# A change to a kernel

A Trainium2 kernel in Tile for eight cores. Each change is traced through the code before it is run; then its result is given, and at the end why.

## The reference

~~~python
import numpy as np
import jax
import jax.numpy as jnp
def _softmax(x, axis=-1):
    return jax.nn.softmax(x, axis=axis)
def _gelu(x):
    return jax.nn.gelu(x, approximate=True)
def _silu(x):
    return jax.nn.silu(x)
def _sigmoid(x):
    return jax.nn.sigmoid(x)
def _layernorm(x, axis=-1, eps=1e-05):
    m = jnp.mean(x, axis=axis, keepdims=True)
    v = jnp.var(x, axis=axis, keepdims=True)
    return (x - m) / jnp.sqrt(v + eps)
def _scatter_add(tgt, idx, src, axis=0):
    return tgt.at[idx].add(src)
def _segment_sum(src, seg, n):
    return jax.ops.segment_sum(src, seg, n)
kernel_name = 'mk_cond_resid_d2_seqx_r2_79a8fd'
def setup_float32(seed: int=0):
    np.random.seed(seed)
    _w = jnp.asarray
    def _rec_inputs():
        import jax
        import jax.numpy as jnp
        _rk = jax.random.key(0)
        x = -0.000125 + 0.9999 * jax.random.normal(jax.random.fold_in(_rk, 1), (32, 512, 512), jnp.float32)
        _lenS = 512 - jax.random.randint(jax.random.fold_in(_rk, 7), (32,), 0, max(1, 512 // 4) + 1, jnp.int32)
        _lenS2 = 512 - jax.random.randint(jax.random.fold_in(_rk, 8), (32,), 0, max(1, 512 // 4) + 1, jnp.int32)
        cond_1024 = 0.00513981 + 1.0024 * jax.random.normal(jax.random.fold_in(_rk, 11), (32, 512), jnp.float32)
        return (x, cond_1024)
    x, cond_1024 = _rec_inputs()
    def _L0_cond_setup():
        import jax, jax.numpy as jnp
        import numpy as np
        IN_FEATURES = 512
        OUT_FEATURES = 512
        BATCH = 32
        SEQ = 512
        EPS = 1e-08
        key = jax.random.key(0)
        k1, k2, k3 = jax.random.split(key, 3)
        Efou = jax.random.normal(k1, (BATCH, SEQ, IN_FEATURES), dtype=jnp.float32)
        y = jax.random.normal(k2, (BATCH, IN_FEATURES), dtype=jnp.float32)
        weight = jax.random.normal(k3, (IN_FEATURES, OUT_FEATURES), dtype=jnp.float32)
        return {'Efou': Efou, 'y': y, 'weight': weight}
    _L0_cond_all = _L0_cond_setup()
    _L0_cond_in = {k: v for k, v in _L0_cond_all.items() if k in ('weight',)}
    del _L0_cond_all
    def _L1_cond_setup():
        import jax, jax.numpy as jnp
        import numpy as np
        import math
        N, T, D, H = (128, 256, 512, 512)
        key = jax.random.key(0)
        k1, k2, k3, k4 = jax.random.split(key, 4)
        x = jax.random.normal(k1, (N, T, D), dtype=jnp.float32)
        h0 = jax.random.normal(k2, (N, H), dtype=jnp.float32)
        Wx = jax.random.normal(k3, (D, H), dtype=jnp.float32) / math.sqrt(D)
        Wh = jax.random.normal(k4, (H, H), dtype=jnp.float32) / math.sqrt(H)
        b = jnp.zeros((H,), dtype=jnp.float32)
        return {'x': x, 'h0': h0, 'Wx': Wx, 'Wh': Wh, 'b': b}
    _L1_cond_all = _L1_cond_setup()
    _L1_cond_in = {k: v for k, v in _L1_cond_all.items() if k in ('Wx', 'Wh', 'b')}
    del _L1_cond_all
    return {'x': x, 'cond_1024': cond_1024, 'L0_cond_weight': _L0_cond_in['weight'], 'L1_cond_Wx': _L1_cond_in['Wx'], 'L1_cond_Wh': _L1_cond_in['Wh'], 'L1_cond_b': _L1_cond_in['b']}
def reference_float32(x, cond_1024, L0_cond_weight, L1_cond_Wx, L1_cond_Wh, L1_cond_b):
    import jax
    import jax.numpy as jnp
    def _L0_cond_ref(Efou, y, weight):
        import jax, jax.numpy as jnp
        import numpy as np
        IN_FEATURES = 512
        OUT_FEATURES = 512
        BATCH = 32
        SEQ = 512
        EPS = 1e-08
        scale = 1.0 / np.sqrt(np.float32(weight.shape[0]))
        ys = y * scale
        d = jax.lax.rsqrt(jnp.einsum('bi,io->bo', ys * ys, weight * weight) + EPS)
        out = jnp.einsum('bsi,io->bso', Efou * ys[:, None, :], weight) * d[:, None, :]
        return out
    def _L1_cond_ref(x, h0, Wx, Wh, b):
        import jax, jax.numpy as jnp
        import numpy as np
        import math
        N, T, D, H = (128, 256, 512, 512)
        xw = jnp.einsum('ntd,dh->nth', x, Wx) + b
        def step(h_prev, xw_t):
            h_next = jnp.tanh(xw_t + h_prev @ Wh)
            return (h_next, h_next)
        _, hs = jax.lax.scan(step, h0, jnp.swapaxes(xw, 0, 1))
        return jnp.swapaxes(hs, 0, 1)
    x = x + _L0_cond_ref(x, cond_1024, L0_cond_weight)
    x = x + _L1_cond_ref(x, cond_1024, L1_cond_Wx, L1_cond_Wh, L1_cond_b)
    return x
_drawn_inputs = setup_float32
def setup_float32(seed=0):
    import zlib
    import numpy as np
    out = dict(_drawn_inputs(seed))
    spreads = {'L1_cond_b': (0.0, 0.1)}
    factors = {}
    for name, (base, spread) in spreads.items():
        noise = np.random.default_rng([zlib.crc32(name.encode()), seed]).standard_normal(out[name].shape)
        drawn = base * np.exp(spread * noise) if base else spread * noise
        out[name] = jnp.asarray(drawn.astype(out[name].dtype))
    for name, factor in factors.items():
        out[name] = (out[name] * factor).astype(out[name].dtype)
    return out
def setup_inputs():
    return {k: jnp.asarray(v).astype(jnp.bfloat16) for k, v in setup_float32(0).items()}
def reference(**inputs):
    out = reference_float32(**{k: v.astype(jnp.float32) for k, v in inputs.items()})
    return jax.tree.map(lambda v: v.astype(jnp.bfloat16), out)
~~~

## The kernel

This version passes the check below.

~~~python
from collections import deque
from contextlib import ExitStack
from concourse import bass, mybir
from concourse.masks import make_identity
from concourse.replica_groups import get_cc_xor_peer_info
BF = mybir.dt.bfloat16
F32 = mybir.dt.float32
ACT = mybir.ActivationFunctionType
OP = mybir.AluOpType
ENG = mybir.EngineType
D = 512
KT = 4
NB = 4
S = 512
C = 12
J = 3
L = 43
M = 16
N0 = 2 * M
N = J * M
OFF = N - N0
WARM = 14
T0 = L - WARM
V = WARM + L
G = 4
NBLK = S * NB // 128
RING = 24 * N
LATE = 12
TOL = 2.0**-7
def input_shard_spec():
    return {
        "x": (("core_a", "core_b", "hbm"), None, None),
        "cond_1024": (("core_a", "core_b", "hbm"), None),
    }
def kernel(tc, ins, outs):
    nc = tc.nc
    x, cond = ins["x"], ins["cond_1024"]
    w_in, wx_in, wh_in, b_in = (
        ins["L0_cond_weight"],
        ins["L1_cond_Wx"],
        ins["L1_cond_Wh"],
        ins["L1_cond_b"],
    )
    out = outs[0]
    es = ExitStack()
    const = es.enter_context(tc.tile_pool(name="const", bufs=1))
    xtp = es.enter_context(tc.tile_pool(name="xtp", bufs=4))
    hp = es.enter_context(tc.tile_pool(name="hp", bufs=3))
    ps_t = es.enter_context(tc.tile_pool(name="ps_t", bufs=2, space=bass.MemoryType.PSUM))
    ps_d = es.enter_context(tc.tile_pool(name="ps_d", bufs=2, space=bass.MemoryType.PSUM))
    ps_z = es.enter_context(tc.tile_pool(name="ps_z", bufs=2, space=bass.MemoryType.PSUM))
    def width(t):
        return N0 if t == 0 else N
    def col(t):
        return 0 if t == 0 else N0 + N * (t - 1)
    def pieces(a, b):
        for t in range(L):
            lo, hi = max(col(t), a), min(col(t) + width(t), b)
            if lo < hi:
                yield t, lo, (t == 0) + (lo - col(t)) // M, (hi - lo) // M
    A0 = col(T0)
    A1 = A0 + (96 if A0 % 128 == 96 else 128)
    BA, BZ = A1 // 128, A0 // 128
    ranges = [(A0, A1), (A1, 128 * BA + 128)]
    ranges += [(128 * i, 128 * i + 128) for i in list(range(BA + 1, NBLK)) + list(range(BZ))]
    ranges += [(128 * BZ, A0)]
    recv = const.tile([128, 8, NBLK, D], BF, name="recv")
    xv = x[:, :, :].rearrange("b s d -> (b s) d").rearrange("(m s) d -> m s d", m=M)
    x_first = const.tile([A1 - A0, D], BF, name="x_first")
    def x_rows(a, b):
        if a == A0:
            return x_first[: b - a, :]
        return recv[a % 128 : a % 128 + b - a, 0, a // 128, :]
    def load_x(engs, a, b):
        for eng, (t, at, j, n) in zip(engs, pieces(a, b)):
            first = L * j - 1 + t
            eng.dma_start(
                out=x_first[at - a : at - a + M * n, :]
                if a == A0
                else recv[at % 128 : at % 128 + M * n, 0, at // 128, :],
                in_=xv[:, first : first + L * (n - 1) + 1 : L, :].rearrange("m j d -> j m d"),
            )
    def load_w(eng, t, src, k0, k1):
        eng.dma_start(
            out=t[:, k0:k1, :], in_=src[128 * k0 : 128 * k1, :].rearrange("(k p) o -> p k o", p=128)
        )
    y_sb = const.tile([NB, D], BF, name="y_sb")
    w_sb = const.tile([128, KT, D], BF, name="w_sb")
    wx_sb = const.tile([128, KT, D], BF, name="wx_sb")
    wh_sb = const.tile([128, KT, D], BF, name="wh_sb")
    bT = const.tile([128, KT], BF, name="bT")
    sp = [nc.sync] * 4
    nc.scalar.dma_start(out=y_sb[:], in_=cond[:, :])
    load_w(nc.sync, w_sb, w_in, 0, 2)
    load_w(nc.sync, w_sb, w_in, 2, 4)
    load_x([nc.scalar] + sp, *ranges[0])
    nc.gpsimd.dma_start(out=bT[:], in_=b_in[:].rearrange("(k p) -> p k", p=128))
    load_x(sp, *ranges[1])
    load_x(sp, *ranges[2])
    load_w(nc.sync, wh_sb, wh_in, 0, 4)
    load_x(sp, *ranges[3])
    for span in ranges[4:]:
        load_x(sp, *span)
    ident = const.tile([128, 128], BF, name="ident")
    make_identity(nc, ident[:])
    def new_z():
        return [ps_z.tile([128, G, 2, 64], F32, name=f"z{f}", tag=f"z{f}") for f in range(2)]
    junk = const.tile([128, 512], BF, name="junk")
    nc.vector.memset(junk[:], 0.0)
    warm_in = const.tile([128, 1], F32, name="warm_in")
    nc.vector.memset(warm_in[:], 1.0)
    def fill(bank, n, cols=512):
        for i in range(n):
            nc.tensor.matmul(
                bank[:].rearrange("p s o n -> p (s o n)")[:, :cols],
                lhsT=junk[:, :128],
                rhs=junk[:, :cols],
                start=True,
                stop=True,
            )
    manual = tc.manual_schedule(engines={ENG.PE, ENG.Activation, ENG.DVE})
    manual.__enter__()
    banks = [bank for _ in range(2) for bank in new_z()]
    for bank, n in zip(banks, (1, 1, 1, 2)):
        fill(bank, n)
    warm_act = const.tile([128, 1], F32, name="warm_act")
    nc.scalar.activation(warm_act[:], warm_in[:], ACT.Sqrt)
    load_w(nc.scalar, wx_sb, wx_in, 0, 4)
    w2 = const.tile([128, KT, D], BF, name="w2")
    yT_ps = ps_t.tile([128, KT, NB], BF, name="yT_ps", tag="tr")
    yT = const.tile([128, KT, NB], F32, name="yT")
    y2T = const.tile([128, KT, NB], BF, name="y2T")
    d_ps = ps_d.tile([128, KT, NB], F32, name="d_ps", tag="dm")
    dT = const.tile([128, KT, NB], F32, name="dT")
    dR = const.tile([128, KT, NB], F32, name="dR")
    yx = const.tile([128, KT, 128], BF, name="yx")
    dx = const.tile([128, KT, M], F32, name="dx")
    def spread(dst, src):
        nc.vector.tensor_copy(
            dst[:, :, :M].rearrange("p k (b m) -> p k b m", b=NB),
            src[:].unsqueeze(3).to_broadcast([128, KT, NB, M // NB]),
        )
    for k in range(KT):
        nc.tensor.transpose(yT_ps[:, k, :], y_sb[:, 128 * k : 128 * k + 128], ident[:NB, :NB])
    fill(banks[2], 1)
    fill(banks[3], 2)
    nc.vector.tensor_mul(w2[:, 0], w_sb[:, 0], w_sb[:, 0])
    nc.scalar.square(w2[:, 1], w_sb[:, 1])
    nc.vector.tensor_copy(yT[:], yT_ps[:])
    nc.vector.tensor_mul(y2T[:], yT[:], yT[:])
    nc.vector.tensor_mul(w2[:, 2], w_sb[:, 2], w_sb[:, 2])
    nc.scalar.square(w2[:, 3], w_sb[:, 3])
    spread(yx, yT)
    nc.vector.tensor_copy(
        yx[:, :, M:].rearrange("p k (i m) -> p k i m", m=M),
        yx[:, :, :M].unsqueeze(2).to_broadcast([128, KT, 128 // M - 1, M]),
    )
    end = const.tile([128, KT, N], BF, name="end")
    head = const.tile([128, KT, N], BF, name="head")
    ring = const.tile([128, KT, RING], BF, name="ring")
    def spans(ap):
        return ap.rearrange("p k (b m) -> p k b m", b=NB)
    nc.vector.tensor_copy(spans(head[:, :, :M])[:, :, :, 0], yT[:])
    def in_ring(t):
        at = (col(t) + OFF) % RING
        return ring[:, :, at : at + width(t)]
    x_tiles = {}
    copies = deque()
    def t_unit(a, b):
        n = b - a
        xT, xs = (xtp.tile([128, KT, 128], BF, name=name)[:, :, :n] for name in ("xT", "xs"))
        x_tiles[a] = xT, xs
        tr = ps_t.tile([128, KT, 128], BF, name="tr", tag="tr")[:, :, :n]
        at = 0 if a == A0 else a % 128
        for k in range(KT):
            nc.tensor.transpose(
                tr[:, k, :],
                x_rows(a, b)[:, 128 * k : 128 * k + 128],
                ident[at : at + n, at : at + n],
            )
        nc.vector.tensor_mul(xs, tr, yx[:, :, :n])
        copies.append((xT, tr))
    def copy_x(copy):
        while copies:
            copy(*copies.popleft())
    x1T = const.tile([128, KT, S * NB], BF, name="x1T")
    pending = []
    def d_unit(a, b, i):
        n = b - a
        xT, xs = x_tiles[a]
        oo = slice(2 * i, 2 * i + 2)
        bank = ps_d.tile([128, 2, 128], F32, name="dm", tag="dm")[:, :, :n]
        for o in range(2):
            for k in range(KT):
                nc.tensor.matmul(
                    bank[:, o],
                    lhsT=w_sb[:, k, 128 * (2 * i + o) : 128 * (2 * i + o) + 128],
                    rhs=xs[:, k],
                    start=(k == 0),
                    stop=(k == KT - 1),
                )
        md = xtp.tile([128, 2, 128], F32, name="md", tag="md")[:, :, :n]
        nc.vector.tensor_mul(
            md.rearrange("p o (i m) -> p o i m", m=M),
            bank.rearrange("p o (i m) -> p o i m", m=M),
            dx[:, oo].unsqueeze(2).to_broadcast([128, 2, n // M, M]),
        )
        if pending:
            pending.pop()()
        eng = nc.gpsimd if (a == A0 and i == 0) or a == A1 else nc.vector
        pending.append(lambda: eng.tensor_add(x1T[:, oo, a:b], md, xT[:, oo]))
        if i == 1:
            pending.pop()()
    xwT = const.tile([128, 2, WARM, 2, N], F32, name="xwT")
    zs = {}
    def chunk_step(v):
        return v + T0 if v < WARM else v - WARM
    def seed(g, f, first, z=None):
        if f == 0:
            zs[g] = z or new_z()
        z = zs[g][f]
        lo, hi = G * g, min(G * g + G, V)
        fresh = min(max(V - WARM, lo), hi)
        if fresh > lo:
            nc.scalar.copy(
                z[:, : fresh - lo, :, :N],
                bT[:, 2 * f : 2 * f + 2]
                .unsqueeze(1)
                .unsqueeze(3)
                .to_broadcast([128, fresh - lo, 2, N]),
            )
        if hi > fresh:
            nc.scalar.copy(
                z[:, fresh - lo : hi - lo, :, :N],
                xwT[:, f, fresh - L : hi - L],
            )
    def x_unit(vs, f):
        v = vs[0]
        z = zs[v // G][f][:, v % G : v % G + len(vs)]
        steps = [chunk_step(u) for u in vs]
        runs = [(0, steps)] if steps[0] > 0 else [(i, [t]) for i, t in enumerate(steps)]
        for i, ts in runs:
            n, at = width(ts[0]), col(ts[0])
            for o in range(2):
                for k in range(KT):
                    nc.tensor.matmul(
                        z[:, i : i + len(ts), o, :n],
                        lhsT=wx_sb[:, k, 128 * (2 * f + o) : 128 * (2 * f + o) + 128],
                        rhs=x1T[:, k, at : at + len(ts) * n].rearrange("p (s n) -> p s n", n=n),
                        start=False,
                        stop=(k == KT - 1),
                        skip_group_check=True,
                    )
        if v < WARM:
            copy = nc.vector.tensor_copy if f == 0 else nc.scalar.copy
            copy(xwT[:, f, v : v + len(vs)], z[:, :, :, :N])
    def x_pairs(lo):
        return [
            [v for v in (j, j + 1) if v < V - WARM] for j in range(lo, V - WARM, 2)
        ]
    work = []
    todo = deque(ranges)
    ready = 0
    for vs in x_pairs(0):
        v = vs[0]
        while ready < sum(width(chunk_step(u)) for u in range(vs[-1] + 1)):
            a, b = todo.popleft()
            ready += b - a
            n = (b - a) / 128
            r = ranges.index((a, b))
            due = (-8, -4.9, -4.8)[r] if r < 3 else v - (8 if (a, b) == ranges[-1] else 8)
            work.append((due, -99, 0.27 * n, lambda a=a, b=b: t_unit(a, b), 1))
            for i in range(2):
                due = (-6, -4.5, -2)[r] + i if r < 3 else v - (5 if (a, b) == ranges[-1] else 6) + i
                work.append((due, -99, 0.53 * n, lambda a=a, b=b, i=i: d_unit(a, b, i), 1))
        for f in range(2):
            early = (v // G - 1) * G + 1 + f
            due = (-4.7 + 0.7 * f, 1)[v // 2] if v < 4 else v - 3 + f * (v % G == 0)
            if v > V - WARM - 8:
                early, due = v - 2 + f, v - 1
            place = 0 if v < WARM and v % G else 2
            work.append((due, early, 0.39, lambda vs=vs, f=f: x_unit(vs, f), place))
    work.sort(key=lambda unit: (unit[0], unit[4]))
    work = deque(work)
    def run(v, late=None):
        done = 0
        share = sum(unit[2] for unit in work) / max(V - WARM - 3 - v, 1)
        if late:
            late()
        while work:
            i = next((i for i, unit in enumerate(work) if unit[1] <= v), None)
            if i is None or (work[0][0] > v and done + work[i][2] / 2 > share):
                break
            i = 0 if work[0][0] <= v else i
            done += work[i][2]
            unit = work[i]
            del work[i]
            unit[3]()
    warm_h = None
    def step(v):
        nonlocal warm_h
        t = chunk_step(v)
        n = N if v < WARM else width(t)
        if v < WARM:
            prev = warm_h
            warm_h = end if v == WARM - 1 else hp.tile([128, KT, N], BF, name="h", tag="h")
            dst = warm_h[:]
        else:
            prev = (end[:, :, :N0], head)[t] if t < 2 else in_ring(t - 1)
            dst = head[:, :, OFF:] if t == 0 else in_ring(t)
        z = zs[v // G]
        if prev is not None:
            for f in range(2):
                for k in range(KT):
                    for o in range(2):
                        nc.tensor.matmul(
                            z[f][:, v % G, o, :n],
                            lhsT=wh_sb[:, k, 256 * f + 128 * o : 256 * f + 128 * o + 128],
                            rhs=prev[:, k],
                            start=False,
                            stop=(k == KT - 1),
                            skip_group_check=True,
                        )
        for f in range(2):
            nc.scalar.activation(
                dst[:, 2 * f : 2 * f + 2, :], z[f][:, v % G, :, :n], ACT.Tanh
            )
    def add_h(blk):
        sm = hp.tile([128, KT, 128], BF, name="sm", tag="sm")
        at = 0
        while at < 128:
            r = (128 * blk + OFF + at) % RING
            n = min(128 - at, RING - r)
            nc.vector.tensor_add(
                sm[:, :, at : at + n],
                ring[:, :, r : r + n],
                x1T[:, :, 128 * blk + at : 128 * blk + at + n],
            )
            at += n
        return sm
    def put_rows(blk, sm):
        po = ps_t.tile([128, D], BF, name="po", tag="tr")
        for k in range(KT):
            nc.tensor.transpose(po[:, 128 * k : 128 * k + 128], sm[:, k, :], ident[:])
        nc.vector.tensor_copy(recv[:, 0, blk, :], po[:])
    df = xtp.tile([128, KT, N], F32, name="df", tag="df", bufs=1)
    def sweeps(first):
        late = None
        v0 = 0 if first else WARM
        pairs = deque(x_pairs(WARM))
        def add_x(g):
            while pairs and pairs[0][0] // G <= g:
                vs = pairs.popleft()
                for f in range(2):
                    x_unit(vs, f)
        if not first:
            for f in range(2):
                seed(v0 // G, f, first)
            add_x(v0 // G)
        seeds = []
        for v in range(v0, V):
            if v > 0:
                step(v)
            rows = None
            t = chunk_step(v)
            if v >= WARM:
                if t == 0:
                    nc.vector.tensor_copy(
                        spans(head[:, :, :M])[:, :, :, 1:],
                        spans(end[:, :, N - M :])[:, :, :, : M // NB - 1],
                    )
                    nc.vector.tensor_copy(in_ring(t), head[:, :, OFF:])
                if (col(t) + width(t)) // 128 > col(t) // 128:
                    blk = (col(t) + width(t)) // 128 - 1
                    rows = lambda blk=blk, sm=add_h(blk): put_rows(blk, sm)
            copy_x(nc.scalar.copy)
            if (v % G == 0 or v == v0) and (v // G + 1) * G < V:
                seeds = [0, 1]
            if seeds:
                seed(v // G + 1, seeds.pop(0), first)
                if seeds and not first:
                    seed(v // G + 1, seeds.pop(0), first)
                if not first:
                    add_x(v // G + 1)
            if first:
                run(v, late)
            elif late:
                late()
            late = rows
        late()
        if first:
            nc.vector.tensor_sub(df[:], in_ring(L - 1), end[:])
        else:
            nc.vector.tensor_copy(end[:], in_ring(L - 1))
    work.popleft()
    t_unit(A0, A1)
    for o in range(KT):
        for k in range(KT):
            nc.tensor.matmul(
                d_ps[:, o, :],
                lhsT=w2[:, k, 128 * o : 128 * o + 128],
                rhs=y2T[:, k, :],
                start=(k == 0),
                stop=(k == KT - 1),
            )
    nc.vector.tensor_scalar(dT[:], d_ps[:], 1.0 / D, 1e-8, OP.mult, OP.add)
    nc.scalar.activation(dT[:], dT[:], ACT.Sqrt, scale=float(D))
    nc.scalar.activation(warm_act[:], dT[:, 0, :1], ACT.Tanh)
    z_first = new_z()
    for f in range(2):
        seed(0, f, True, z_first)
    copy_x(nc.vector.tensor_copy)
    nc.vector.reciprocal(dR[:], dT[:])
    spread(dx, dR)
    fill(banks[2], 1)
    while work[0][0] < 0:
        if work[0][0] == -4.9:
            fill(banks[2], 1)
        unit = work.popleft()
        unit[3]()
        if unit[0] == -4:
            step(0)
        if work[0][0] > -5:
            copy_x(nc.scalar.copy)
    sweeps(True)
    manual.__exit__(None, None, None)
    worst = const.tile([128, 1], F32, name="worst")
    good = const.tile([128, 1], BF, name="good")
    ones = const.tile([128, 1], BF, name="ones")
    nc.vector.memset(ones[:], 1.0)
    nc.vector.tensor_reduce(
        worst[:],
        df[:].rearrange("p k n -> p (k n)"),
        mybir.AxisListType.X,
        OP.max,
        apply_absolute_value=True,
    )
    nc.vector.tensor_scalar(good[:], worst[:], TOL, None, OP.is_le)
    cnt_ps = ps_t.tile([1, 1], F32, name="cnt", tag="tr")
    nc.tensor.matmul(cnt_ps[:], lhsT=good[:], rhs=ones[:], start=True, stop=True)
    cnt = const.tile([1, 1], F32, name="cnt")
    cnts = const.tile([1, 8, 1], F32, name="cnts")
    nc.vector.tensor_copy(cnt[:], cnt_ps[:])
    ov = out[:, :, :].rearrange("b s d -> (b s) d").rearrange(
        "(r m s) d -> r m s d", r=8, m=M
    )
    def gather(cc):
        for arm in tc.SwitchCoreId([ENG.Pool, ENG.SP, ENG.Activation], n=128):
            rank = arm.logical % 8
            if rank == 0:
                cc.wait_entry_barrier(synchronizes=[recv[:, 1:]])
                tot = 0
                for peer in range(1, 8):
                    info = get_cc_xor_peer_info(arm.logical + peer, peer)
                    tot += bin(info.peer_dma_mask).count("1")
                for blk in range(NBLK):
                    cc.wait_inc(cc.sems[blk], tot, acquire=[recv[:, 1:, blk, :]])
                    for t, at, j, n in pieces(128 * blk, 128 * blk + 128):
                        for i in range(n):
                            p = at % 128 + M * i
                            other = nc.gpsimd if blk < LATE else nc.scalar
                            eng = other if p // M % 2 else nc.sync
                            eng.dma_start(
                                out=ov[:, :, L * (j + i) - 1 + t, :].rearrange("r m d -> m r d"),
                                in_=recv[p : p + M, :, blk, :],
                            )
            else:
                info = get_cc_xor_peer_info(arm.logical, rank)
                for blk in range(NBLK):
                    cc.remote_dma(
                        recv[:, rank, blk, :],
                        recv[:, 0, blk, :],
                        remote_sem=cc.sems[blk],
                        pid=info.peer_pid,
                        routing_id=info.peer_routing_id,
                        dma_engine_mask=info.peer_dma_mask,
                    )
    with tc.collective(
        replica_groups=[list(range(8))],
        shared_outs=[recv[:, 1:], cnts[:]],
        sems=NBLK + 1,
    ) as cc:
        gather(cc)
        flag_sem = cc.sems[NBLK]
        cc.remote_dma_broadcast_einops(
            cnts[:], cnt[:], remote_sem=flag_sem, repeat="R p f -> S p R f"
        )
        cc.wait_inc(flag_sem, 16, acquire=[cnts[:]])
    total = const.tile([1, 1], F32, name="total")
    nc.vector.reduce_sum(total[:], cnts[:].rearrange("p r f -> p (r f)"), axis=mybir.AxisListType.X)
    passed = const.tile([1, 1], mybir.dt.int32, name="passed")
    nc.vector.tensor_scalar(passed[:], total[:], 1024.0, None, OP.is_equal)
    ok = nc.values_load(passed[:1, :1], min_val=0, max_val=1)
    with tc.If(ok == 0):
        with tc.For_i(0, C):
            sweeps(False)
        with tc.collective(
            replica_groups=[list(range(8))], shared_outs=[recv[:, 1:]], sems=NBLK
        ) as cc2:
            gather(cc2)
    es.close()
~~~

## The check

Each version is built for the chip and then run in the instruction-level simulator with its race detector on. The run must end, and the outputs must be finite and agree with the reference within bounds. A version can fail by a data race, a semaphore race, a deadlock, NaN or inf, wrong values, a read of memory that it has not written, or a refusal by the build. The simulator fills memory that was never written with NaN and refuses most reads of bytes that still belong to an earlier tile. Tile gives a tile its slot at its first write; tiles of one tag take their slots in the order in which the code first writes them, while other ready work may be reordered; a deadlock over slots is found when the kernel is built.

## Change 1, to the kernel above

~~~diff
--- before.py
+++ after.py
@@ -275,7 +275,7 @@
                 work.append((due, -99, 0.53 * n, lambda a=a, b=b, i=i: d_unit(a, b, i), 1))
         for f in range(2):
             early = (v // G - 1) * G + 1 + f
-            due = (-4.7 + 0.7 * f, 1)[v // 2] if v < 4 else v - 3 + f * (v % G == 0)
+            due = (-4.7 + 0.7 * f, 1.5)[v // 2] if v < 4 else v - 3 + f * (v % G == 0)
             if v > V - WARM - 8:
                 early, due = v - 2 + f, v - 1
             place = 0 if v < WARM and v % G else 2
~~~

### Trace

1. The diff has one hunk. In the `work` construction, `due` for pair `v = 2` (where `v // 2 == 1`) moves from 1 to 1.5 for both `f`. It alters only where two `x_unit([2, 3], f)` calls are issued. These touch PSUM `z0`/`z1` of group 0 (entries 2 and 3), read `wx_sb` and `x1T`, and write `xwT[:, f, 2:4]`. No shape, tag or semaphore line changes.

2. Geometry. With T0 = 29, `A0 = col(29) = 32 + 48*28 = 1376`. Its remainder mod 128 is 96, so `A1 = 1472`, BA = 11 and BZ = 10. The ranges are r0 (1376,1472), r1 (1472,1536), r2 (1536,1664), r3 (1664,1792), r4, r5, then ten blocks from 0, then (1280,1376): 17 in all. Pair 2 covers steps 31 and 32, columns 1472 to 1568, which r1 and r2 supply with all dues negative. Its input is therefore ready early.

3. Order of work after the negative loop `while work[0][0] < 0`. For r3, `t_unit` is due 6-8 = -2 and is gone; its `d_unit`s are due 0 and 1. For r4, `t_unit` is due 0 and its `d_unit`s 2 and 3. Pair 4 has dues 1 and 2, with early 1 and 2. The sort gives: due 0, d(r3,0), t(r4); due 1, d(r3,1) at place 1, x(4,f0) at place 2; due 1.5, x(2,f0), x(2,f1); then due 2. Before the change, x(2,·) headed due 1 through place 0.

4. Does any `run` call before `step(2)` still take x(2,·)? The loop in `sweeps(True)` issues `step(v)` first and `run(v, late)` afterwards, so only `run(0)` and `run(1)` precede `step(2)`. A unit not yet due goes only if `done + work[i][2] / 2` does not exceed `share`.

5. `run(0)`. Remaining cost: t units 0.27*12.75 = 3.44, d units 1.06*13.75 = 14.58, x units 21*2*0.39 = 16.38, total 34.40. The divisor is 57-14-3-0 = 40, so the share is 0.86. Due units d(r3,0) and t(r4) are issued, done = 0.80. The next is d(r3,1), due 1 > 0: 0.80 + 0.265 = 1.065 > 0.86, so the loop breaks.

6. `run(1)`. The share is 33.60/39 = 0.861. Due at 1: d(r3,1) gives 0.53, and x(4,f0), with early 1, gives 0.92. The head is now x(2,f0), due 1.5 > 1. 0.92 + 0.195 = 1.115 > 0.861, so the loop breaks. Neither x(2,·) is issued.

7. `step(2)` accumulates `wh_sb` products onto `z[f][:, 2]`, which holds only the bias from `seed(0, f, True, z_first)`, then applies Tanh. The input term is missing. Is this a read of unwritten memory? No: `seed` wrote `bT` into all four entries, so the numbers are finite.

8. `run(2)` then issues x(2,f0) and x(2,f1). They add with `start=False` onto entry 2, which now holds bias plus h·Wh. The following line `copy(xwT[:, f, v : v + len(vs)], z[:, :, :, :N])` saves that sum. So `xwT[:, :, 2]` contains a stale recurrent term, while entry 3 is saved clean before `step(3)`.

9. Who reads it? `seed` copies `xwT[:, f, fresh - L : hi - L]` for v from 43. Index 2 feeds v = 45, t = 31. There `step(45)` adds h·Wh again, so tanh sees the recurrence about twice. Those states go through `in_ring(31)` and `add_h` into the output.

10. Can contraction or the fallback hide it? The missing input in warm-up may fade over the eleven later steps. The doubled term acts at t = 31 itself: three positions per sequence, then a decaying trail. If `df` trips the tolerance, `sweeps(False)` seeds from the same `xwT` and repeats the fault.

11. Could a race or cycle come first? Entry 2 is read by Tanh and then written by TensorE in program order, a tracked write-after-read on a tile. The Trainium skill's PSUM page says matmuls without `first_mm` add where the bit is set and that ScalarE writes leave bits alone; the bits are those of the unchanged `fill` matmuls. `z` tiles of group 0 are last used at `step(3)`, and x(2,·) comes earlier, so the slot order of tag `z0`/`z1` is unchanged.

12. Forecast: the late `x_unit` is certain from the printed arithmetic and is met on every schedule. It yields finite but substantially wrong states at t = 31 in each chunk. Wrong values is the expected failure.

Verdict before the run: it gives wrong values (chance of passing: 4 in 100).

### Result

The version gave wrong values.

~~~text
AssertionError: relative error 3.621513e-02 > 2e-2
assert 0.036215133094894804 < 0.02
~~~

## Trying a fix

Steps 5 to 8 already found the fault. Due 1.5 misses `run(1)`, so `x_unit([2, 3], f)` follows `step(2)` and `xwT` keeps the recurrent term. That agrees with relative error 3.621513e-02 against 2e-2. A repair must issue both units in `run(1)`, behind the units due at 1.

~~~diff
--- before.py
+++ after.py
@@ -290,7 +290,7 @@
         while work:
             i = next((i for i, unit in enumerate(work) if unit[1] <= v), None)
-            if i is None or (work[0][0] > v and done + work[i][2] / 2 > share):
+            if i is None or (work[0][0] > v + 0.5 and done + work[i][2] / 2 > share):
                 break
-            i = 0 if work[0][0] <= v else i
+            i = 0 if work[0][0] <= v + 0.5 else i
             done += work[i][2]
             unit = work[i]
~~~

Every other due that `run` meets is an integer, so only 1.5 is affected. `run(1)` issues d(r3,1), x(4,f0), x(2,f0), x(2,f1), before `step(2)`. Their set equals that of the original `run(1)`, and later runs are unchanged. The new risk is x(4,f0) ahead of x(2,·), but `seed(1, 0, True)` ran at v = 0 and its `x1T` columns, 1568 to 1664, lie in r2. A pass is very likely. Chance of passing: 95 in 100.

The patched version passed the check.

The pass confirms that both x(2,·) units before `step(2)` cure the fault; the patched version was not run on a chip. The 1.5 and its ordering behind d(r3,1) and x(4,f0) are kept. The delay past `run(1)` is given up: both units are again issued there, as in the original. "A repair must issue both units in `run(1)`" is too strict: `run(0)` also precedes `step(2)`. Nor must they stand behind the units due at 1, for the original issues them ahead of those. The two changed tests, which stand in one hunk, were not tried apart.

## Why change 1 failed

The deciding rule is in the code: `step` tests nothing about its input product, so an x unit has to be issued before its step. Before the change, due 1 made both x(2,·) units obligatory in `run(1)`, whatever the share. The patched tests restore that obligation for 1.5. A chip would be harmed too, since the emitted order itself computes wrong sums.

The trace in hindsight. The forecast was right and for the right cause; steps 5 and 6 decided it, and their shares and break sums recount exactly. Step 10 is false in "three positions per sequence": t = 31 has N = 48 columns over NB = 4 sequences, so it is 12 positions per sequence (three per segment, four segments each). The result settles that the error survives to the output; it does not show whether `sweeps(False)` ran. No step rested on left-out lines.

To carry over. When a due value changes in a list scheduler whose steps only assume their inputs were issued, replay the selection loop with its share up to the consuming step, then follow any saved copy of the accumulator to its later readers.
